# A change to a kernel

A Trainium2 kernel in raw Bass. Each change is traced through the code before it is run; then its result is given, and at the end why.

## The kernel

This version passes the check below. Parts that the changes do not touch are left out, as marked.

~~~python
from contextlib import ExitStack
import numpy as np
import concourse.bass as bass
from concourse import mybir
ALU = mybir.AluOpType
ACT = mybir.ActivationFunctionType
F32 = mybir.dt.float32
BF16 = mybir.dt.bfloat16
F32R = mybir.dt.float32r
U32 = mybir.dt.uint32
AX_X = mybir.AxisListType.X
P = 128
T = 2048
NT = T // P
CH = 512
NC_ = T // CH
TPC = CH // P
EPS = 1e-5
# ... lines 19 to 21 left out
DI, DS, DCONV, DTR = 256, 16, 4, 8
ND = DI // P
E1, I1, GROUPS, TOPG, TOP1 = 16, 64, 4, 2, 4
SCALING = 2.5
LEVELS = 7
class Line:
    def __init__(self, sem):
        self.sem, self.n = sem, 0
    def mark(self, ins):
        self.n += 1
        ins.then_inc(self.sem, 1)
    def wait(self, eng):
        eng.wait_ge(self.sem, self.n)
    def after(self, eng, ins):
        self.mark(ins)
        self.wait(eng)
class Core:
    def __init__(self, nc, ctx):
        self.nc, self.ctx = nc, ctx
        self.w = {}
        self.stage_sems = []
        self.dve_line = Line(self.sem("dve_line"))
        self.act_line = Line(self.sem("act_line"))
    def sem(self, name):
        self.stage_sems.append(self.nc.alloc_semaphore(name=name))
        return self.stage_sems[-1]
    def sb(self, name, shape, dt=F32):
        return self.ctx.enter_context(self.nc.sbuf_tensor(name, shape, dt))
# ... lines 50 to 53 left out
def tile_of(a, t):
    return a[:, t * P:(t + 1) * P]
class LayerNorm:
    def __init__(self, core, ctx, name, src, out, outT, gain=None, shift=None, banks=(0, 1), high=None):
        nc = core.nc
        self.core, self.src, self.out, self.outT = core, src, out, outT
        self.high = high
        self.gain, self.shift, self.banks = gain, shift, banks
        def sb(n, shape):
            return ctx.enter_context(nc.sbuf_tensor(f"{name}_{n}", shape, F32))
        self.stats = sb("stats", [P, NT, 6])
        self.mv = sb("mv", [P, NT, 2])
        self.veps = sb("veps", [P, NT])
        self.root = sb("root", [P, NT])
        self.warm = sb("warm", [P, 1])
# ... lines 69 to 71 left out
        self.rstd = sb("rstd", [P, NT])
        self.var_ready = core.sem(f"{name}_var_ready")
        self.rooted = core.sem(f"{name}_rooted")
        self.normed = core.sem(f"{name}_normed")
        self.turned = core.sem(f"{name}_turned")
        self.T_ready = core.sem(f"{name}_T_ready")
    def vector(self, dve, after_norm=lambda i: None, after_stats=lambda i: None):
        nc, line = self.core.nc, self.core.dve_line
        for i, part in enumerate(self.parts):
# ... lines 81 to 100 left out
    def scalar(self, act, after_root=lambda i: None):
        nc = self.core.nc
        self.core.act_line.after(act, nc.scalar.activation(self.warm[:], self.core.one[:], ACT.Sqrt))
        for i, part in enumerate(self.parts):
            act.wait_ge(self.var_ready, i + 1)
            nc.scalar.activation(self.root[:, part], self.veps[:, part], ACT.Sqrt).then_inc(self.rooted, 1)
            after_root(i)
            if self.outT is not None:
                self.copy_turned(act, range(part.start // TPC, part.stop // TPC))
    def copy_turned(self, act, chunks):
        nc = self.core.nc
        for c in chunks:
            act.wait_ge(self.turned, c + 1)
            bank = self.core.ps[:, self.banks[c % 2], :]
# ... lines 115 to 123 left out
    def tensor(self, pe, then=lambda c: None):
        nc, core = self.core.nc, self.core
        for c in range(NC_):
            if c >= 2:
                pe.wait_ge(self.T_ready, c - 1)
            for k in range(TPC):
                pe.wait_ge(self.normed, c * TPC + k + 1)
                last = nc.tensor.transpose(core.ps[:, self.banks[c % 2], k * P:(k + 1) * P],
                                           self.out[:, c * TPC + k, :], core.ident[:])
            last.then_inc(self.turned, 1)
            for done in {0: (0,), 1: (), NC_ - 1: (NC_ - 2, NC_ - 1)}.get(c, (c - 1,)):
                then(done)
class SplitRows:
    def __init__(self, core, ctx, tag, units, width):
        nc = core.nc
        self.core = core
        self.x_high = ctx.enter_context(nc.sbuf_tensor(f"{tag}_x_high", [P, T], F32R))
        self.x_low = ctx.enter_context(nc.sbuf_tensor(f"{tag}_x_low", [P, T], F32R))
        self.w_high = ctx.enter_context(nc.sbuf_tensor(f"{tag}_w_high", [P, units, width], F32R))
        self.w_low = ctx.enter_context(nc.sbuf_tensor(f"{tag}_w_low", [P, units, width], F32R))
        self.x_cut = core.sem(f"{tag}_x_cut")
        self.w_rounded = core.sem(f"{tag}_w_rounded")
        self.w_cut = core.sem(f"{tag}_w_cut")
    def round_weight(self, u, weight):
        self.core.nc.scalar.copy(self.w_high[:, u, :], weight).then_inc(self.w_rounded, 1)
    def cut_weight(self, dve, u, weight):
        dve.wait_ge(self.w_rounded, u + 1)
        self.core.nc.vector.tensor_tensor(self.w_low[:, u, :], weight, self.w_high[:, u, :].bitcast(F32),
                                          ALU.subtract).then_inc(self.w_cut, 1)
    def cut_rows(self, dve, c, ln):
        dve.wait_ge(ln.T_ready, c + 1)
        cols = slice(c * CH, (c + 1) * CH)
        self.core.nc.vector.tensor_tensor(self.x_low[:, cols], self.core.xnT[:, cols],
                                          self.x_high[:, cols].bitcast(F32), ALU.subtract).then_inc(self.x_cut, 1)
    def matmul(self, bank, u, cols, chunk):
        nc = self.core.nc
# ... lines 160 to 165 stand in the diff
    NPART, KROWS = 3, 6 * HD
    HALF = P // 2
    ROWS = HALF + KROWS + NPART
    QPARTS = ((0, 3), (0, 2), (0, 1))
    KTIMES = (3, 2, 1)
    RING = 4
# ... lines 172 to 176 left out
    S_BANK, S_RING, O_BANK = 4, 3, 7
    VROWS = 2 * HD
    with ExitStack() as ctx:
        def sb(name, shape, dt=F32):
            return ctx.enter_context(nc.sbuf_tensor(name, shape, dt))
        xn, xnT = core.xn, core.xnT
        ln = LayerNorm(core, ctx, "ln_a", core.x, xn, xnT)
# ... lines 184 to 188 left out
        probs = sb("probs", [P, RING, T])
# ... lines 190 to 238 left out
        block = ctx.enter_context(nc.Block())
# ... lines 240 to 465 left out
            def body(j, units, first=False):
                for us in range(units):
                    if us % NT == 2 and not (first and us == 2):
                        evacuate(j * NBUF + (us // NT - 1))
                    unit(j, us, first and us < RING)
# ... lines 471 to 476 left out
        def _(dve):
# ... lines 478 to 481 left out
            for which in range(2):
                base = 3 * NC_ * which
                for step in range(3):
                    for c in range(NC_):
                        cols = slice(c * CH, (c + 1) * CH)
                        rest, (p0, p1, p2) = whole[which][:, cols], (parts[:, which, p, cols] for p in range(NPART))
                        if step == 0:
                            dve.wait_ge(first_parts, which * NC_ + c + 1)
                            ins = nc.vector.tensor_tensor(rest, rest, p0, ALU.subtract)
# ... lines 491 to 532 left out
    nc, line = core.nc, core.dve_line
    ne = scores.shape[-1]
    kth = top8[:, :, k - 1:k].to_broadcast([P, NT, ne])
    line.mark(nc.vector.tensor_tensor(work["gt"][:], scores, kth, ALU.is_gt))
    line.after(dve, nc.vector.tensor_tensor(work["eq"][:], scores, kth, ALU.is_equal))
    line.mark(nc.vector.tensor_tensor_scan(out=work["nth"][:].rearrange("p t e -> p (t e)"),
                                           data0=keep[:].rearrange("p t e -> p (t e)"),
                                           data1=work["eq"][:].rearrange("p t e -> p (t e)"),
                                           initial=0.0, op0=ALU.mult, op1=ALU.add))
    line.after(dve, nc.vector.tensor_reduce(work["above"][:], work["gt"][:], AX_X, ALU.add))
    line.after(dve, nc.vector.tensor_scalar(work["room"][:], work["above"][:], -1.0, float(k), ALU.mult, ALU.add))
    line.after(dve, nc.vector.tensor_tensor(work["nth"][:], work["nth"][:],
                                            work["room"][:].unsqueeze(2).to_broadcast([P, NT, ne]), ALU.is_le))
    line.after(dve, nc.vector.tensor_tensor(work["nth"][:], work["nth"][:], work["eq"][:], ALU.mult))
    line.after(dve, nc.vector.tensor_tensor(work["sel"][:], work["gt"][:], work["nth"][:], ALU.add))
# ... lines 548 to 550 left out
    UNITS = E0 * NH
    UP, DOWN = 0, 4
    with ExitStack() as ctx:
        def sb(name, shape, dt=F32):
            return ctx.enter_context(nc.sbuf_tensor(f"{tag}_{name}", shape, dt))
        cut = SplitRows(core, ctx, tag, E0, 2 * H0)
        ln = LayerNorm(core, ctx, f"ln_{tag}", core.x, core.xn, core.xnT, banks=(4, 5), high=cut.x_high)
        xnT = core.xnT
        AHEAD = 4
        scores = sb("scores", [P, NT, E0])
        top8 = sb("top8", [P, NT, 8])
        keep = sb("keep", [P, NT, E0])
        work = {n: sb(n, [P, NT, E0]) for n in ("gt", "eq", "nth", "sel")}
        work.update({n: sb(n, [P, NT]) for n in ("above", "room")})
        expd = sb("expd", [P, NT, E0])
        probs = sb("probs", [P, NT, E0])
        total = sb("total", [P, NT])
        gate = [sb(f"gate{i}", [P, CH]) for i in range(2)]
        hidden = [sb(f"hidden{i}", [P, NH, CH]) for i in range(2)]
        scored = core.sem(f"{tag}_scored")
        exp_in = core.sem(f"{tag}_exp_in")
        exp_out = core.sem(f"{tag}_exp_out")
        up_done = core.sem(f"{tag}_up")
        gate_done = core.sem(f"{tag}_gate")
        hidden_done = core.sem(f"{tag}_hidden")
        down_done = core.sem(f"{tag}_down")
        added = core.sem(f"{tag}_added")
        block = ctx.enter_context(nc.Block())
# ... lines 579 to 581 left out
            def up(j, u, chunk):
                e, half = u // NH, u % NH
                if isinstance(j, int) and half == 0:
                    pe.wait_ge(cut.w_cut, e + 1)
                if not (isinstance(j, int) and u < 2):
                    pe.wait_ge(hidden_done, j * UNITS + (u - 1))
                for k in range(2):
                    col = (k * NH + half) * P
                    cut.matmul(core.ps[:, UP + 2 * (u % 2) + k, :], e, slice(col, col + P), chunk).then_inc(up_done, 1)
# ... lines 591 to 600 left out
            def body(j, chunk):
                for e in range(E0):
                    for half in range(NH):
                        if e or not isinstance(j, int):
                            up(j, e * NH + half, chunk)
                    if e:
                        down(j, e - 1)
                down(j, E0 - 1)
# ... lines 609 to 626 left out
            def silu(j, units):
                for u in units:
                    act.wait_ge(up_done, j * (2 * UNITS) + (2 * u + 1))
                    if not (isinstance(j, int) and u < 2):
                        act.wait_ge(hidden_done, j * UNITS + (u - 1))
                    nc.scalar.activation(gate[u % 2][:], core.ps[:, UP + 2 * (u % 2), :], ACT.Silu).then_inc(gate_done, 1)
# ... lines 633 to 647 left out
            def multiply(j, u):
                dve.wait_ge(gate_done, j * UNITS + (u + 1))
                dve.wait_ge(up_done, j * (2 * UNITS) + (2 * u + 2))
                e = u // NH
                if not (isinstance(j, int) and e < 2) and u % NH == 0:
                    dve.wait_ge(down_done, j * E0 + (e - 1))
                nc.vector.tensor_tensor(hidden[e % 2][:, u % NH, :], gate[u % 2][:], core.ps[:, UP + 2 * (u % 2) + 1, :],
                                        ALU.mult).then_inc(hidden_done, 1)
# ... lines 656 to 660 left out
            def cut_rows(i):
                if i:
                    cut.cut_rows(dve, 0, ln)
# ... lines 664 to 677 left out
            line.after(dve, nc.vector.tensor_tensor(expd[:], expd[:], work["sel"][:], ALU.mult))
# ... lines 679 to 711 left out
        def sb(name, shape, dt=F32):
            return ctx.enter_context(nc.sbuf_tensor(f"s_{name}", shape, dt))
        delta = [sb(f"delta{d}", [P, T]) for d in range(ND)]
        xn2 = delta[0][:].rearrange("p (t d) -> p t d", d=P)
        xnT = core.xnT
# ... lines 717 to 721 left out
        xs = [sb(f"xs{d}", [P, T]) for d in range(ND)]
# ... lines 723 to 774 left out
        UNITS = DS * ND
        block = ctx.enter_context(nc.Block())
# ... lines 777 to 785 left out
            def body(j, cols):
                for s in range(DS):
                    if not (isinstance(j, int) and s < B_RING):
                        sp.wait_ge(dbx_done, j * UNITS + (s - B_RING + 1) * ND)
                    sp.dma_start(b_rows[s % B_RING][:],
                                 b_dram[s:s + 1, cols].to_broadcast([P, CH])).then_inc(b_loaded[s % B_RING], 16)
# ... lines 792 to 1062 left out
def linear_attention(core):
    nc, w = core.nc, core.w
    SCALE = float(HD) ** -0.5 / P
    with ExitStack() as ctx:
        def sb(name, shape, dt=F32):
            return ctx.enter_context(nc.sbuf_tensor(f"l_{name}", shape, dt))
        ln = LayerNorm(core, ctx, "ln_l", core.x, core.xn, core.xnT)
        xnT = core.xnT
# ... lines 1071 to 1088 left out
        turned = core.sem("l_turned")
# ... lines 1090 to 1096 left out
        added = core.sem("l_added")
        bias_added = core.sem("l_bias")
        block = ctx.enter_context(nc.Block())
        @block.gpsimd
        def _(pool):
            core.loaded(pool, "bo")
            pool.wait_ge(ln.normed, NT)
            for t in range(NT):
                nc.gpsimd.tensor_tensor(core.x[:, t, :], core.x[:, t, :], w["bo"][:], ALU.add).then_inc(bias_added, 1)
# ... lines 1106 to 1155 left out
        def _(act):
# ... lines 1157 to 1175 left out
        def _(dve):
# ... lines 1177 to 1181 left out
            for g in range(NC_):
                dve.wait_ge(qv_done, 2 * g + 1)
                src = core.ps[:, 6, :].rearrange("p (k d) -> p k d", d=P)
                cols = slice(g * TPC, (g + 1) * TPC)
                line.after(dve, nc.vector.tensor_reduce(q_max[:, cols], src, AX_X, ALU.max))
                nc.vector.tensor_tensor(q_tok[:, cols, :], src, q_max[:, cols].unsqueeze(2).to_broadcast([P, TPC, P]),
                                        ALU.subtract).then_inc(q_shifted, 1)
            for g in range(NC_):
                dve.wait_ge(q_exp, g + 1)
                cols = slice(g * TPC, (g + 1) * TPC)
                line.mark(nc.vector.tensor_reduce(q_sum[:, cols], q_tok[:, cols, :], AX_X, ALU.add))
            line.wait(dve)
            line.after(dve, nc.vector.reciprocal(q_sum[:], q_sum[:]))
            dve.wait_ge(k_exp, 1)
            line.after(dve, nc.vector.reciprocal(k_max[:], k_sum[:]))
# ... lines 1197 to 1202 left out
            for t in range(NT):
                if t % TPC == 0:
                    dve.wait_ge(out_done, t // TPC + 1)
                nc.vector.scalar_tensor_tensor(out=core.x[:, t, :],
                                               in0=core.ps[:, 4 + t // TPC, (t % TPC) * P:(t % TPC + 1) * P],
                                               scalar=q_sum[:, t:t + 1], in1=core.x[:, t, :],
                                               op0=ALU.mult, op1=ALU.add).then_inc(added, 1)
            dve.wait_ge(added, NT)
def experts_top4(core, tag):
    nc, w = core.nc, core.w
# ... lines 1213 to 1397 stand in the diff
        def sb(name, shape, dt=F32):
            return ctx.enter_context(nc.sbuf_tensor(f"g_{name}", shape, dt))
        ln = LayerNorm(core, ctx, "ln_g", core.x, core.xn, core.xnT)
        xnT = core.xnT
        qT = sb("qT", [P, T])
        fT = sb("fT", [P, T])
# ... lines 1404 to 1409 left out
        gate = sb("gate", [P, NT, P])
# ... lines 1411 to 1414 left out
        o_gated, o_normed, o_T = core.xn, k_tok, kd[0]
        ln_o = LayerNorm(core, ctx, "ln_go", o_gated, o_normed, o_T[:], w["ln_w"][:], None)
# ... lines 1417 to 1425 left out
        turned = core.sem("g_turned")
# ... lines 1427 to 1432 left out
        added = core.sem("g_added")
        block = ctx.enter_context(nc.Block())
# ... lines 1435 to 1441 left out
        def _(pool):
# ... lines 1443 to 1453 left out
        def _(pe):
# ... lines 1455 to 1457 left out
            for name in ("lg", "q", "g1", "v", "gate"):
                for c in range(NC_):
# ... lines 1460 to 1465 left out
                    bank = core.ps[:, 4 + n % 4, :]
# ... lines 1467 to 1556 left out
        def _(dve):
# ... lines 1558 to 1566 left out
            def take(step):
                for g in range(NC_):
# ... lines 1569 to 1571 left out
                    if step == 0:
                        ins = nc.vector.tensor_tensor(dst, src, core.ident[:].unsqueeze(1).to_broadcast([P, TPC, P]),
# ... lines 1574 to 1606 left out
            for t in range(1, NT):
# ... lines 1608 to 1612 left out
                else:
                    dve.wait_ge(state_done, t - 1)
                    ins = nc.vector.scalar_tensor_tensor(out=states[:, t, :], in0=states[:, t - 1, :],
# ... lines 1616 to 1670 left out
def constants():
# ... lines 1672 to 1677 left out
    earlier = np.tril(np.ones((GROUPS, GROUPS), np.float32), -1)
    return {"pick": pick, "masks": np.stack(masks, 1).astype(np.int32),
            "earlier": np.broadcast_to(earlier.reshape(1, -1), (P, GROUPS * GROUPS))}
def stack(nc, x, out, weights, ident, stages):
    with ExitStack() as ctx:
        core = Core(nc, ctx)
        core.ps = ctx.enter_context(nc.psum_tensor("ps", [P, 8, CH], F32))
        core.x = core.sb("x_res", [P, NT, P])
        core.xn = core.sb("xn", [P, NT, P])
        core.xnT = core.sb("xnT", [P, T])
        core.ident = core.sb("ident", [P, P])
        core.one = core.sb("one", [P, 1])
        core.o_zeroed = core.sem("o_zeroed")
        x_loaded, out_stored = core.sem("x_loaded"), core.sem("out_stored")
        w_loaded = {}
        for name, ap in weights.items():
            core.w[name] = core.sb(f"w_{name}", list(ap.shape), ap.dtype)
            w_loaded[name] = core.sem(f"loaded_{name}")
        def loaded(eng, *names):
            for n in names:
                eng.wait_ge(w_loaded[n], 16)
# ... lines 1699 to 1701 left out
        core.loaded = loaded
        core.load_weights = load_weights
        with nc.Block() as block:
            @block.vector
            def _(dve):
                core.dve_line.after(dve, nc.vector.memset(core.one[:], 1.0))
            @block.sync
            def _(sp):
                sp.dma_start(core.ident[:], ident).then_inc(x_loaded, 16)
                sp.dma_start(core.x[:], x[0].rearrange("(t p) d -> p t d", p=P)).then_inc(x_loaded, 16)
# ... lines 1712 to 1718 stand in the diff
            @block.sync
            def _(sp):
                sp.dma_start(out[0].rearrange("(t p) d -> p t d", p=P), core.x[:]).then_inc(out_stored, 16)
                sp.wait_ge(out_stored, 16)
                for name in weights:
                    sp.wait_ge(w_loaded[name], 16)
STAGES = ((softmax_attention,), (experts_top2, "e1"), (selective_scan,), (experts_top2, "e2"),
          (linear_attention,), (experts_top4, "m1"), (gated_linear_attention,), (experts_top4, "m2"))
def kernel(**inputs):
# ... lines 1728 to 1731 left out
    def given(name, a):
        a = np.ascontiguousarray(a)
        arrays[name] = a
        return nc.dram_tensor(name, a.shape, mybir.dt.from_np(a.dtype), kind="ExternalInput").ap()
    x = given("x_dram", inputs["L0_attn_a_x"])
    ident = given("ident_dram", np.eye(P, dtype=np.float32))
    for name, (source, layout) in WEIGHTS.items():
        sources = (source,) if isinstance(source, str) else source
# ... lines 1740 to 1742 left out
    out = nc.dram_tensor("out_dram", (1, T, P), F32, kind="ExternalOutput").ap()
# ... lines 1744 to 1746 left out
~~~

## The check

Each version is built for the chip and then run in the instruction-level simulator with its race detector on. The run must end, and the outputs must be finite and agree with the reference within bounds. A version can fail by a data race, a semaphore race, a deadlock, NaN or inf, wrong values, a read of memory that it has not written, or a refusal by the build. The simulator fills memory that was never written with NaN and refuses most reads of bytes that still belong to an earlier tile.

## Change 1, to the kernel above

~~~diff
--- before.py
+++ after.py
@@ -160,6 +160,68 @@
         nc.tensor.matmul(bank, self.w_high[:, u, cols], self.x_high[:, chunk], start=True, stop=False)
         nc.tensor.matmul(bank, self.w_low[:, u, cols], self.x_high[:, chunk], start=False, stop=False)
         return nc.tensor.matmul(bank, self.w_high[:, u, cols], self.x_low[:, chunk], start=False, stop=True)
+class ChunkNorm:
+    def __init__(self, core, ctx, name, src, out, outT, bank, high, low):
+        nc = core.nc
+        self.core, self.src, self.out, self.outT = core, src, out, outT
+        self.bank, self.high, self.low = bank, high, low
+        def sb(n, shape):
+            return ctx.enter_context(nc.sbuf_tensor(f"{name}_{n}", shape, F32))
+        self.stats = sb("stats", [P, NT, 6])
+        self.mv = sb("mv", [P, NT, 2])
+        self.veps = sb("veps", [P, NT])
+        self.power = sb("power", [P, TPC])
+        self.rstd = sb("rstd", [P, NT])
+        self.power_set = core.sem(f"{name}_power_set")
+        self.var_ready = core.sem(f"{name}_var_ready")
+        self.rooted = core.sem(f"{name}_rooted")
+        self.normed = core.sem(f"{name}_normed")
+        self.turned = core.sem(f"{name}_turned")
+        self.high_ready = core.sem(f"{name}_high_ready")
+        self.T_ready = core.sem(f"{name}_T_ready")
+        self.x_cut = core.sem(f"{name}_x_cut")
+    def stat_rows(self, dve, c):
+        nc, line = self.core.nc, self.core.dve_line
+        tiles = range(c * TPC, (c + 1) * TPC)
+        for t in tiles:
+            line.mark(nc.vector.bn_stats(self.stats[:, t, :], self.src[:, t, :]))
+        line.wait(dve)
+        for t in tiles:
+            line.mark(nc.vector.bn_aggr(self.mv[:, t, :], self.stats[:, t, :]))
+        line.wait(dve)
+        part = slice(c * TPC, (c + 1) * TPC)
+        nc.vector.tensor_scalar(self.veps[:, part], self.mv[:, part, 1], EPS, None, ALU.add).then_inc(self.var_ready, 1)
+    def set_power(self, pool):
+        self.core.nc.gpsimd.memset(self.power[:], -0.5).then_inc(self.power_set, 1)
+        pool.wait_ge(self.power_set, 1)
+    def root(self, pool, c):
+        part = slice(c * TPC, (c + 1) * TPC)
+        pool.wait_ge(self.var_ready, c + 1)
+        self.core.nc.gpsimd.tensor_tensor(self.rstd[:, part], self.veps[:, part], self.power[:],
+                                          ALU.pow).then_inc(self.rooted, 1)
+    def norm_rows(self, dve, c):
+        dve.wait_ge(self.rooted, c + 1)
+        for t in range(c * TPC, (c + 1) * TPC):
+            self.core.nc.vector.tensor_scalar(self.out[:, t, :], self.src[:, t, :], self.mv[:, t, 0:1],
+                                              self.rstd[:, t:t + 1], ALU.subtract, ALU.mult).then_inc(self.normed, 1)
+    def turn(self, pe, c):
+        nc, core = self.core.nc, self.core
+        for k in range(TPC):
+            pe.wait_ge(self.normed, c * TPC + k + 1)
+            last = nc.tensor.transpose(core.ps[:, self.bank, k * P:(k + 1) * P], self.out[:, c * TPC + k, :],
+                                       core.ident[:])
+        last.then_inc(self.turned, 1)
+    def copy_turned(self, act, c):
+        nc = self.core.nc
+        act.wait_ge(self.turned, c + 1)
+        bank, cols = self.core.ps[:, self.bank, :], slice(c * CH, (c + 1) * CH)
+        nc.scalar.copy(self.high[:, cols], bank).then_inc(self.high_ready, 1)
+        nc.scalar.copy(self.outT[:, cols], bank).then_inc(self.T_ready, 1)
+    def cut_rows(self, dve, c):
+        cols = slice(c * CH, (c + 1) * CH)
+        dve.wait_ge(self.high_ready, c + 1)
+        self.core.nc.vector.tensor_tensor(self.low[:, cols], self.core.ps[:, self.bank, :],
+                                          self.high[:, cols].bitcast(F32), ALU.subtract).then_inc(self.x_cut, 1)
 def softmax_attention(core):
     nc, w = core.nc, core.w
     SCALE = float(HD) ** -0.5
@@ -1213,185 +1275,321 @@
     PAIRS = E1 // 2
     UNITS = PAIRS + 1
     PG = E1 // GROUPS
-    UP, DOWN, S_BANK = 0, 4, 7
+    SETS, P_RING = 3, 6
+    DOWN, SCRATCH = 2 * SETS, 2 * SETS + 1
+    LAST = NC_ * UNITS
     with ExitStack() as ctx:
         def sb(name, shape, dt=F32):
             return ctx.enter_context(nc.sbuf_tensor(f"{tag}_{name}", shape, dt))
-        ln = LayerNorm(core, ctx, f"ln_{tag}", core.x, core.xn, core.xnT, banks=(4, 5))
+        cut = SplitRows(core, ctx, tag, UNITS, 2 * P)
         xnT = core.xnT
+        ln = ChunkNorm(core, ctx, f"ln_{tag}", core.x, core.xn, xnT, SCRATCH, cut.x_high, cut.x_low)
         scores = sb("scores", [P, NT, E1])
         choice = sb("choice", [P, NT, E1])
         tmp_scores = sb("tmp_scores", [P, NT, E1])
         top8 = sb("top8", [P, NT, 8])
-        keep = sb("keep", [P, NT, E1])
-        work = {n: sb(n, [P, NT, E1]) for n in ("gt", "eq", "nth", "sel")}
-        work.update({n: sb(n, [P, NT]) for n in ("above", "room")})
-        hi = sb("hi", [P, NT * GROUPS, 2])
-        lo = sb("lo", [P, NT * GROUPS, 2])
-        g_best = sb("g_best", [P, NT * GROUPS])
-        g_next = sb("g_next", [P, NT * GROUPS])
-        g_low = sb("g_low", [P, NT * GROUPS])
-        g_beats = sb("g_beats", [P, NT * GROUPS, GROUPS])
-        g_ties = sb("g_ties", [P, NT * GROUPS, GROUPS])
-        g_rank = sb("g_rank", [P, NT * GROUPS])
-        probs = sb("probs", [P, NT, E1 + 1])
-        total = sb("total", [P, NT])
-        gate = [sb(f"gate{i}", [P, CH]) for i in range(2)]
-        hidden = [sb(f"hidden{i}", [P, CH]) for i in range(2)]
+        keep = sb("keep", [P, TPC, E1])
+        gt, eq, nth, sel = (sb(n, [P, TPC, E1]) for n in ("gt", "eq", "nth", "sel"))
+        above, room, total = (sb(n, [P, TPC]) for n in ("above", "room", "total"))
+        hi, lo = (sb(n, [P, TPC * GROUPS, 2]) for n in ("hi", "lo"))
+        g_best, g_next, g_low, g_rank = (sb(n, [P, TPC * GROUPS]) for n in ("g_best", "g_next", "g_low", "g_rank"))
+        g_beats, g_ties = (sb(n, [P, TPC, GROUPS, GROUPS]) for n in ("g_beats", "g_ties"))
+        probs = sb("probs", [P, NT, E1])
+        probsT = sb("probsT", [E1, CH])
+        spread = [sb(f"spread{i}", [P, CH]) for i in range(P_RING)]
+        gate = [sb(f"gate{i}", [P, CH]) for i in range(SETS)]
+        hidden = [sb(f"hidden{i}", [P, CH]) for i in range(SETS)]
+        warm = sb("warm", [P, 1])
+        pd = nc.dram_tensor(f"{tag}_probs_dram", (NC_, E1, CH), F32).ap()
         scored = core.sem(f"{tag}_scored")
         tanh_done = core.sem(f"{tag}_tanh")
+        probs_ready = core.sem(f"{tag}_probs_ready")
+        probs_turned = core.sem(f"{tag}_probs_turned")
+        probs_copied = core.sem(f"{tag}_probs_copied")
+        probs_stored = core.sem(f"{tag}_probs_stored")
+        spread_loaded = [core.sem(f"{tag}_spread_loaded{i}") for i in range(P_RING)]
         up_done = core.sem(f"{tag}_up")
         gate_done = core.sem(f"{tag}_gate")
+        scaled = core.sem(f"{tag}_scaled")
         hidden_done = core.sem(f"{tag}_hidden")
         down_done = core.sem(f"{tag}_down")
         added = core.sem(f"{tag}_added")
         block = ctx.enter_context(nc.Block())
-        def experts(u):
-            return 2 if u < PAIRS else 1
-        ADDS = (2 * PAIRS + 1) * TPC
+        def rows_of(u):
+            return P if u else I1
+        @block.sync
+        def _(sp):
+            for c in range(NC_):
+                sp.wait_ge(probs_copied, c + 1)
+                sp.dma_start(pd[c], probsT[:]).then_inc(probs_stored, 16)
+                sp.wait_ge(probs_stored, 16 * (c + 1))
+                for pair in range(PAIRS):
+                    m = c * PAIRS + pair
+                    if m >= P_RING:
+                        sp.wait_ge(scaled, m - P_RING + 1)
+                    for i in range(2):
+                        sp.dma_start(spread[m % P_RING][i * I1:(i + 1) * I1, :],
+                                     pd[c, 2 * pair + i:2 * pair + i + 1, :].to_broadcast([I1, CH])).then_inc(
+                                         spread_loaded[m % P_RING], 16)
+        @block.gpsimd
+        def _(pool):
+            ln.set_power(pool)
+            ln.root(pool, 0)
+            ln.root(pool, 1)
+            for g in range(LAST):
+                c, u = g // UNITS, g % UNITS
+                if u:
+                    m = c * PAIRS + u - 1
+                    pool.wait_ge(gate_done, g + 1)
+                    pool.wait_ge(spread_loaded[m % P_RING], 32 * (m // P_RING + 1))
+                    nc.gpsimd.tensor_tensor(gate[g % SETS][:], gate[g % SETS][:], spread[m % P_RING][:],
+                                            ALU.mult).then_inc(scaled, 1)
+                if u == 7 and c + 2 < NC_:
+                    ln.root(pool, c + 2)
         @block.tensor
         def _(pe):
-            core.loaded(pe, "gate1", "w_up1", "w_down1", "sh_up", "sh_down")
-            def up(j, u, chunk):
-                if not (isinstance(j, int) and u < 2):
-                    pe.wait_ge(hidden_done, j * UNITS + (u - 1))
+            def score(c):
+                pe.wait_ge(ln.T_ready, c + 1)
+                if c:
+                    pe.wait_ge(ln.x_cut, c + 1)
+                bank = SCRATCH if c else DOWN
+                for k in range(TPC):
+                    last = nc.tensor.matmul(core.ps[:, bank, k * E1:(k + 1) * E1], tile_of(xnT, c * TPC + k),
+                                            w["gate1"][:], start=True, stop=True)
+                last.then_inc(scored, 1)
+            def turn_probs(c):
+                pe.wait_ge(probs_ready, c + 1)
+                if c == 0:
+                    pe.wait_ge(ln.x_cut, 1)
+                for k in range(TPC):
+                    last = nc.tensor.transpose(core.ps[0:E1, SCRATCH, k * P:(k + 1) * P], probs[:, c * TPC + k, :],
+                                               core.ident[:])
+                last.then_inc(probs_turned, 1)
+            def up(g):
+                c, u = g // UNITS, g % UNITS
+                cols = slice(c * CH, (c + 1) * CH)
+                if g >= SETS:
+                    pe.wait_ge(hidden_done, g - SETS + 1)
+                if u == 0:
+                    pe.wait_ge(ln.x_cut, c + 1)
+                if c == 0:
+                    pe.wait_ge(cut.w_cut, 1 + (u + 1) // 2)
                 for k in range(2):
-                    weight = w["w_up1"][:, u, k, :] if u < PAIRS else w["sh_up"][:, k, :]
-                    nc.tensor.matmul(core.ps[:, UP + 2 * (u % 2) + k, :], weight, chunk,
-                                     start=True, stop=True).then_inc(up_done, 1)
-            def down(j, u):
-                pe.wait_ge(hidden_done, j * UNITS + (u + 1))
-                if isinstance(j, int) and u == 1:
+                    cut.matmul(core.ps[:, 2 * (g % SETS) + k, :], u, slice(k * P, (k + 1) * P), cols).then_inc(up_done, 1)
+            def down(g):
+                c, u = g // UNITS, g % UNITS
+                pe.wait_ge(hidden_done, g + 1)
+                if u == 0 and c == 0:
                     pe.wait_ge(tanh_done, 1)
-                elif not isinstance(j, int) or u > 1:
-                    pe.wait_ge(added, j * ADDS + max(u - 1, 0) * 2 * TPC)
+                elif u == 0:
+                    pe.wait_ge(added, c)
                 for k in range(TPC):
-                    for i in range(experts(u)):
-                        part = slice(I1 * i, I1 * (i + 1))
-                        weight = w["w_down1"][part, u, :] if u < PAIRS else w["sh_down"][:]
-                        last = nc.tensor.matmul(core.ps[:, DOWN + 2 * (u % 2) + i, k * P:(k + 1) * P],
-                                                hidden[u % 2][part, k * P:(k + 1) * P], weight, start=True, stop=True)
+                    weight = w["w_down1"][:, u - 1, :] if u else w["sh_down"][:]
+                    last = nc.tensor.matmul(core.ps[:, DOWN, k * P:(k + 1) * P],
+                                            hidden[g % SETS][0:rows_of(u), k * P:(k + 1) * P], weight,
+                                            start=u == 0, stop=u == UNITS - 1)
                 last.then_inc(down_done, 1)
-            def body(j, chunk):
-                for u in range(UNITS):
-                    if u >= 2 or not isinstance(j, int):
-                        up(j, u, chunk)
-                    if u:
-                        down(j, u - 1)
-                down(j, UNITS - 1)
-            def start(c):
-                pe.wait_ge(ln.T_ready, c + 1)
-                for t in range(c * TPC, (c + 1) * TPC):
-                    last = nc.tensor.matmul(core.ps[:, S_BANK, t * E1:(t + 1) * E1], tile_of(xnT, t), w["gate1"][:],
-                                            start=True, stop=True)
-                if c == 0:
-                    for u in range(2):
-                        up(0, u, xnT[:, 0:CH])
-                if c == NC_ - 1:
-                    last.then_inc(scored, 1)
-            ln.tensor(pe, start)
-            body(0, xnT[:, 0:CH])
-            with pe.Fori(1, NC_) as j:
-                body(j, xnT[:, bass.ds(j * CH, CH)])
+            core.loaded(pe, "gate1", "w_down1", "sh_down")
+            ln.turn(pe, 0)
+            score(0)
+            up(0)
+            turn_probs(0)
+            for g in range(1, SETS):
+                up(g)
+            for g in range(LAST):
+                c, u = g // UNITS, g % UNITS
+                if g == 1:
+                    pe.wait_ge(probs_copied, 1)
+                    ln.turn(pe, 1)
+                    score(1)
+                if u == 7 and c + 1 < NC_:
+                    turn_probs(c + 1)
+                if u == 8 and c + 2 < NC_:
+                    pe.wait_ge(probs_copied, c + 2)
+                    ln.turn(pe, c + 2)
+                if u == 0 and c and c + 1 < NC_:
+                    score(c + 1)
+                down(g)
+                if g + SETS < LAST:
+                    up(g + SETS)
         @block.scalar
         def _(act):
-            def silu(j, units):
-                for u in units:
-                    act.wait_ge(up_done, j * (2 * UNITS) + (2 * u + 1))
-                    if not (isinstance(j, int) and u < 2):
-                        act.wait_ge(hidden_done, j * UNITS + (u - 1))
-                    nc.scalar.activation(gate[u % 2][:], core.ps[:, UP + 2 * (u % 2), :],
-                                         ACT.Silu).then_inc(gate_done, 1)
-            ln.scalar(act)
-            act.wait_ge(scored, 1)
-            nc.scalar.activation(scores[:], core.ps[:, S_BANK, 0:NT * E1].rearrange("p (t e) -> p t e", e=E1),
-                                 ACT.Tanh, scale=0.5).then_inc(tanh_done, 1)
-            silu(0, range(UNITS))
-            with act.Fori(1, NC_) as j:
-                silu(j, range(UNITS))
+            def tanh(c):
+                act.wait_ge(scored, c + 1)
+                bank = SCRATCH if c else DOWN
+                nc.scalar.activation(scores[:, c * TPC:(c + 1) * TPC, :],
+                                     core.ps[:, bank, 0:TPC * E1].rearrange("p (t e) -> p t e", e=E1),
+                                     ACT.Tanh, scale=0.5).then_inc(tanh_done, 1)
+            def silu(g):
+                u = g % UNITS
+                act.wait_ge(up_done, 2 * g + 1)
+                if g >= SETS:
+                    act.wait_ge(hidden_done, g - SETS + 1)
+                nc.scalar.activation(gate[g % SETS][0:rows_of(u), :], core.ps[0:rows_of(u), 2 * (g % SETS), :],
+                                     ACT.Silu).then_inc(gate_done, 1)
+            def copy_probs(c):
+                act.wait_ge(probs_turned, c + 1)
+                if c:
+                    act.wait_ge(probs_stored, 16 * c)
+                nc.scalar.copy(probsT[:], core.ps[0:E1, SCRATCH, :]).then_inc(probs_copied, 1)
+            core.act_line.after(act, nc.scalar.activation(warm[:], core.one[:], ACT.Silu))
+            core.loaded(act, "w_up1")
+            core.loaded(act, "sh_up")
+            nc.scalar.copy(cut.w_high[:, 0, :], w["sh_up"][:].rearrange("p k d -> p (k d)")).then_inc(cut.w_rounded, 1)
+            for i in range(PAIRS // 2):
+                nc.scalar.copy(cut.w_high[:, 1 + 2 * i:3 + 2 * i, :],
+                               w["w_up1"][:, 2 * i:2 * i + 2, :, :].rearrange("p u k d -> p u (k d)")).then_inc(
+                                   cut.w_rounded, 1)
+            ln.copy_turned(act, 0)
+            tanh(0)
+            for g in range(LAST):
+                c, u = g // UNITS, g % UNITS
+                silu(g)
+                if g == 0:
+                    copy_probs(0)
+                if g == SETS:
+                    ln.copy_turned(act, 1)
+                    tanh(1)
+                if u == 0 and c:
+                    copy_probs(c)
+                if u == 1 and c and c + 1 < NC_:
+                    ln.copy_turned(act, c + 1)
+                if u == 2 and c and c + 1 < NC_:
+                    tanh(c + 1)
         @block.vector
         def _(dve):
             line = core.dve_line
-            def multiply(j, u):
-                dve.wait_ge(gate_done, j * UNITS + (u + 1))
-                dve.wait_ge(up_done, j * (2 * UNITS) + (2 * u + 2))
-                if not (isinstance(j, int) and u < 2):
-                    dve.wait_ge(down_done, j * UNITS + (u - 1))
-                nc.vector.tensor_tensor(hidden[u % 2][:], gate[u % 2][:],
-                                        core.ps[:, UP + 2 * (u % 2) + 1, :], ALU.mult).then_inc(hidden_done, 1)
+            def multiply(g):
+                c, u = g // UNITS, g % UNITS
+                rows = slice(0, rows_of(u))
+                if u:
+                    dve.wait_ge(scaled, c * PAIRS + u)
+                else:
+                    dve.wait_ge(gate_done, g + 1)
+                dve.wait_ge(up_done, 2 * g + 2)
+                if g >= SETS:
+                    dve.wait_ge(down_done, g - SETS + 1)
+                nc.vector.tensor_tensor(hidden[g % SETS][rows, :], gate[g % SETS][rows, :],
+                                        core.ps[rows, 2 * (g % SETS) + 1, :], ALU.mult).then_inc(hidden_done, 1)
+            def add(c):
+                dve.wait_ge(down_done, (c + 1) * UNITS)
+                xs = core.x[:, c * TPC:(c + 1) * TPC, :]
+                nc.vector.tensor_tensor(xs, xs, core.ps[:, DOWN, :].rearrange("p (k d) -> p k d", d=P),
+                                        ALU.add).then_inc(added, 1)
+            def cut_shared():
+                dve.wait_ge(cut.w_rounded, 1)
+                nc.vector.tensor_tensor(cut.w_low[:, 0, :], w["sh_up"][:].rearrange("p k d -> p (k d)"),
+                                        cut.w_high[:, 0, :].bitcast(F32), ALU.subtract).then_inc(cut.w_cut, 1)
+            def cut_weights():
+                for i in range(PAIRS // 2):
+                    dve.wait_ge(cut.w_rounded, i + 2)
+                    nc.vector.tensor_tensor(cut.w_low[:, 1 + 2 * i:3 + 2 * i, :],
+                                            w["w_up1"][:, 2 * i:2 * i + 2, :, :].rearrange("p u k d -> p u (k d)"),
+                                            cut.w_high[:, 1 + 2 * i:3 + 2 * i, :].bitcast(F32),
+                                            ALU.subtract).then_inc(cut.w_cut, 1)
+            def rate_groups(c):
+                part = slice(c * TPC, (c + 1) * TPC)
+                if c == 0:
+                    core.loaded(dve, "e_bias", "earlier")
+                dve.wait_ge(tanh_done, c + 1)
+                line.after(dve, nc.vector.tensor_scalar(scores[:, part, :], scores[:, part, :], 0.5, 0.5, ALU.mult, ALU.add))
+                line.after(dve, nc.vector.tensor_tensor(choice[:, part, :], scores[:, part, :],
+                                                        w["e_bias"][:].unsqueeze(1).to_broadcast([P, TPC, E1]), ALU.add))
+                quads = choice[:, part, :].rearrange("p t (g i k) -> p (t g) i k", g=GROUPS, k=2)
+                line.mark(nc.vector.tensor_tensor(hi[:], quads[:, :, :, 0], quads[:, :, :, 1], ALU.max))
+                line.after(dve, nc.vector.tensor_tensor(lo[:], quads[:, :, :, 0], quads[:, :, :, 1], ALU.min))
+                line.mark(nc.vector.tensor_tensor(g_best[:], hi[:, :, 0], hi[:, :, 1], ALU.max))
+                line.mark(nc.vector.tensor_tensor(g_next[:], hi[:, :, 0], hi[:, :, 1], ALU.min))
+                line.after(dve, nc.vector.tensor_tensor(g_low[:], lo[:, :, 0], lo[:, :, 1], ALU.max))
+                line.after(dve, nc.vector.tensor_tensor(g_next[:], g_next[:], g_low[:], ALU.max))
+                line.after(dve, nc.vector.tensor_tensor(g_best[:], g_best[:], g_next[:], ALU.add))
+            def rank_groups(c):
+                best = g_best[:].rearrange("p (t g) -> p t g", g=GROUPS)
+                other = best.unsqueeze(2).to_broadcast([P, TPC, GROUPS, GROUPS])
+                mine = best.unsqueeze(3).to_broadcast([P, TPC, GROUPS, GROUPS])
+                line.mark(nc.vector.tensor_tensor(g_beats[:], other, mine, ALU.is_gt))
+                line.after(dve, nc.vector.tensor_tensor(g_ties[:], other, mine, ALU.is_equal))
+                earlier = w["earlier"][:].unsqueeze(1).to_broadcast([P, TPC, GROUPS * GROUPS])
+                ties = g_ties[:].rearrange("p t g h -> p t (g h)")
+                line.after(dve, nc.vector.tensor_tensor(ties, ties, earlier, ALU.mult))
+                line.after(dve, nc.vector.tensor_tensor(g_beats[:], g_beats[:], g_ties[:], ALU.add))
+                line.after(dve, nc.vector.tensor_reduce(g_rank[:], g_beats[:].rearrange("p t g h -> p (t g) h"), AX_X,
+                                                        ALU.add))
+                line.after(dve, nc.vector.tensor_scalar(g_rank[:], g_rank[:], float(TOPG), None, ALU.is_lt))
+            def find_best(c):
+                part = slice(c * TPC, (c + 1) * TPC)
+                line.after(dve, nc.vector.tensor_tensor(
+                    tmp_scores[:, part, :].rearrange("p t (g k) -> p (t g) k", g=GROUPS),
+                    choice[:, part, :].rearrange("p t (g k) -> p (t g) k", g=GROUPS),
+                    g_rank[:].unsqueeze(2).to_broadcast([P, TPC * GROUPS, PG]), ALU.mult))
+                for t in range(c * TPC, (c + 1) * TPC):
+                    line.mark(nc.vector.max(top8[:, t, :], tmp_scores[:, t, :]))
+                line.wait(dve)
+                kth = top8[:, part, TOP1 - 1:TOP1].to_broadcast([P, TPC, E1])
+                line.mark(nc.vector.tensor_tensor(gt[:], tmp_scores[:, part, :], kth, ALU.is_gt))
+                line.after(dve, nc.vector.tensor_tensor(eq[:], tmp_scores[:, part, :], kth, ALU.is_equal))
+            def select(c):
+                line.mark(nc.vector.tensor_tensor_scan(out=nth[:].rearrange("p t e -> p (t e)"),
+                                                       data0=keep[:].rearrange("p t e -> p (t e)"),
+                                                       data1=eq[:].rearrange("p t e -> p (t e)"),
+                                                       initial=0.0, op0=ALU.mult, op1=ALU.add))
+                line.after(dve, nc.vector.tensor_reduce(above[:], gt[:], AX_X, ALU.add))
+                line.after(dve, nc.vector.tensor_scalar(room[:], above[:], -1.0, float(TOP1), ALU.mult, ALU.add))
+                line.after(dve, nc.vector.tensor_tensor(nth[:], nth[:], room[:].unsqueeze(2).to_broadcast([P, TPC, E1]),
+                                                        ALU.is_le))
+                line.after(dve, nc.vector.tensor_tensor(nth[:], nth[:], eq[:], ALU.mult))
+                line.after(dve, nc.vector.tensor_tensor(sel[:], gt[:], nth[:], ALU.add))
+            def weigh(c):
+                part = slice(c * TPC, (c + 1) * TPC)
+                line.after(dve, nc.vector.tensor_tensor(gt[:], scores[:, part, :], sel[:], ALU.mult))
+                line.after(dve, nc.vector.tensor_reduce(total[:], gt[:], AX_X, ALU.add))
+                line.after(dve, nc.vector.tensor_scalar(total[:], total[:], 1e-20, 1.0 / SCALING, ALU.add, ALU.mult))
+                line.after(dve, nc.vector.reciprocal(total[:], total[:]))
+                nc.vector.tensor_tensor(probs[:, part, :], gt[:], total[:].unsqueeze(2).to_broadcast([P, TPC, E1]),
+                                        ALU.mult).then_inc(probs_ready, 1)
             line.after(dve, nc.vector.memset(keep[:], 1.0))
             line.mark(nc.vector.memset(keep[:, :, 0:1], 0.0))
-            line.mark(nc.vector.memset(probs[:, :, E1:E1 + 1], 1.0))
-            ln.vector(dve)
-            core.loaded(dve, "e_bias", "earlier")
-            dve.wait_ge(tanh_done, 1)
-            line.after(dve, nc.vector.tensor_scalar(scores[:], scores[:], 0.5, 0.5, ALU.mult, ALU.add))
-            line.after(dve, nc.vector.tensor_tensor(choice[:], scores[:],
-                                                    w["e_bias"][:].unsqueeze(1).to_broadcast([P, NT, E1]), ALU.add))
-            quads = choice[:].rearrange("p t (g i k) -> p (t g) i k", g=GROUPS, k=2)
-            line.mark(nc.vector.tensor_tensor(hi[:], quads[:, :, :, 0], quads[:, :, :, 1], ALU.max))
-            line.after(dve, nc.vector.tensor_tensor(lo[:], quads[:, :, :, 0], quads[:, :, :, 1], ALU.min))
-            line.mark(nc.vector.tensor_tensor(g_best[:], hi[:, :, 0], hi[:, :, 1], ALU.max))
-            line.mark(nc.vector.tensor_tensor(g_next[:], hi[:, :, 0], hi[:, :, 1], ALU.min))
-            line.after(dve, nc.vector.tensor_tensor(g_low[:], lo[:, :, 0], lo[:, :, 1], ALU.max))
-            line.after(dve, nc.vector.tensor_tensor(g_next[:], g_next[:], g_low[:], ALU.max))
-            line.after(dve, nc.vector.tensor_tensor(g_best[:], g_best[:], g_next[:], ALU.add))
-            mine = g_best[:].unsqueeze(2).to_broadcast([P, NT * GROUPS, GROUPS])
-            for g in range(GROUPS):
-                of_group = g_best[:].rearrange("p (t g) -> p t g", g=GROUPS)
-                mine = of_group[:, :, g:g + 1].to_broadcast([P, NT, GROUPS])
-                beats = g_beats[:].rearrange("p (t g) h -> p t g h", g=GROUPS)[:, :, g, :]
-                ties = g_ties[:].rearrange("p (t g) h -> p t g h", g=GROUPS)[:, :, g, :]
-                line.mark(nc.vector.tensor_tensor(beats, of_group, mine, ALU.is_gt))
-                line.mark(nc.vector.tensor_tensor(ties, of_group, mine, ALU.is_equal))
-            line.wait(dve)
-            earlier = w["earlier"][:].unsqueeze(1).to_broadcast([P, NT, GROUPS * GROUPS])
-            ties = g_ties[:].rearrange("p (t g) h -> p t (g h)", g=GROUPS)
-            line.after(dve, nc.vector.tensor_tensor(ties, ties, earlier, ALU.mult))
-            line.after(dve, nc.vector.tensor_tensor(g_beats[:], g_beats[:], g_ties[:], ALU.add))
-            line.after(dve, nc.vector.tensor_reduce(g_rank[:], g_beats[:], AX_X, ALU.add))
-            line.after(dve, nc.vector.tensor_scalar(g_rank[:], g_rank[:], float(TOPG), None, ALU.is_lt))
-            line.after(dve, nc.vector.tensor_tensor(
-                tmp_scores[:].rearrange("p t (g k) -> p (t g) k", g=GROUPS),
-                choice[:].rearrange("p t (g k) -> p (t g) k", g=GROUPS),
-                g_rank[:].unsqueeze(2).to_broadcast([P, NT * GROUPS, PG]), ALU.mult))
-            for u in range(2):
-                multiply(0, u)
-            for t in range(NT):
-                line.mark(nc.vector.max(top8[:, t, :], tmp_scores[:, t, :]))
-            line.wait(dve)
-            pick_top(core, dve, tmp_scores[:], top8, keep, work, TOP1)
-            line.after(dve, nc.vector.tensor_tensor(work["gt"][:], scores[:], work["sel"][:], ALU.mult))
-            line.after(dve, nc.vector.tensor_reduce(total[:], work["gt"][:], AX_X, ALU.add))
-            line.after(dve, nc.vector.tensor_scalar(total[:], total[:], 1e-20, None, ALU.add))
-            line.after(dve, nc.vector.reciprocal(total[:], total[:]))
-            line.after(dve, nc.vector.tensor_scalar(total[:], total[:], SCALING, None, ALU.mult))
-            line.after(dve, nc.vector.tensor_tensor(probs[:, :, 0:E1], work["gt"][:],
-                                                    total[:].unsqueeze(2).to_broadcast([P, NT, E1]), ALU.mult))
-            def add(j, u):
-                for i in range(experts(u)):
-                    e = 2 * u + i
-                    if i == 0:
-                        dve.wait_ge(down_done, j * UNITS + (u + 1))
-                    for k in range(TPC):
-                        if e:
-                            dve.wait_ge(added, j * ADDS + ((e - 1) * TPC + k + 1))
-                        t = j * TPC + k
-                        xs = core.x[:, bass.ds(t, 1), :].rearrange("p t d -> p (t d)")
-                        nc.vector.scalar_tensor_tensor(out=xs, in0=core.ps[:, DOWN + 2 * (u % 2) + i, k * P:(k + 1) * P],
-                                                       scalar=probs[:, bass.ds(t, 1), e], in1=xs,
-                                                       op0=ALU.mult, op1=ALU.add).then_inc(added, 1)
-            def body(j):
-                for u in range(UNITS):
-                    if u >= 2 or not isinstance(j, int):
-                        multiply(j, u)
-                    if u:
-                        add(j, u - 1)
-                add(j, UNITS - 1)
-            body(0)
-            with dve.Fori(1, NC_) as j:
-                body(j)
-            dve.wait_ge(added, NC_ * ADDS)
+            ln.stat_rows(dve, 0)
+            ln.norm_rows(dve, 0)
+            cut_shared()
+            ln.cut_rows(dve, 0)
+            rate_groups(0)
+            rank_groups(0)
+            find_best(0)
+            select(0)
+            weigh(0)
+            multiply(0)
+            cut_weights()
+            ln.stat_rows(dve, 1)
+            ln.norm_rows(dve, 1)
+            ln.cut_rows(dve, 1)
+            for g in range(LAST):
+                c, u = g // UNITS, g % UNITS
+                if g:
+                    multiply(g)
+                if u == 0 and c:
+                    add(c - 1)
+                if c + 1 < NC_:
+                    if u == 1:
+                        rate_groups(c + 1)
+                    elif u == 2:
+                        rank_groups(c + 1)
+                    elif u == 3:
+                        find_best(c + 1)
+                    elif u == 4:
+                        select(c + 1)
+                    elif u == 5:
+                        dve.wait_ge(probs_ready, c + 1)
+                        weigh(c + 1)
+                if c + 2 < NC_:
+                    if u == 6:
+                        ln.stat_rows(dve, c + 2)
+                    elif u == 7:
+                        ln.norm_rows(dve, c + 2)
+                    elif u == 8:
+                        ln.cut_rows(dve, c + 2)
+            add(NC_ - 1)
+            dve.wait_ge(added, NC_)
 def gated_linear_attention(core):
     nc, w = core.nc, core.w
     with ExitStack() as ctx:
@@ -1712,7 +1910,7 @@
                 sp.wait_ge(x_loaded, 32)
         core.stage_sems = []
         for i, (build, *args) in enumerate(stages):
-            if i == len(STAGES) // 2 - 1:
+            if i in (3, 6):
                 core.clear_sems()
             build(core, *args)
         with nc.Block() as block:
~~~

### Trace

1. The hunks in order.
   - New class `ChunkNorm`: per-chunk statistics, the root on the Pool engine by `ALU.pow`, one PSUM bank, and semaphores `power_set`, `var_ready`, `rooted`, `normed`, `turned`, `high_ready`, `T_ready`, `x_cut`.
   - `experts_top4`: banks 0-5 become three up/gate sets, with DOWN = 6 and SCRATCH = 7. The F32R split covers 9 units. Probabilities go through DRAM `pd` to the `spread` ring of 6. Down products accumulate in one bank over u = 0..8.
   - All five engine programs of that stage are rewritten as static loops over LAST = 36.
   - `stack`: `core.clear_sems()` runs at i = 3 and i = 6, before only at 3.

2. Shapes. `w_high[:, 0, :]` is 256 wide and takes `sh_up` as `(k d)`. The old code used `sh_up[:, k, :]` for a full `core.ps[:, ...]` output, so d = 128 and the sizes agree. `w_down1[:, u - 1, :]` has 128 rows for two experts against `hidden[...][0:128]`. Unit 0 uses 64 rows on both sides, since the old code paired `sh_down[:]` with hidden rows 0:64. Shapes close.

3. Weight semaphores. `w_rounded` reaches 5 (one shared, four double units). `up` waits on `w_cut` for 1 + (u+1)//2: u=0 for 1, u=1 and 2 for 2, u=8 for 5. The cuts are posted in that order, so this closes.

4. Can the start deadlock? PE runs turn(0), score(0), up(0), turn_probs(0), up(1), up(2). DVE reaches `weigh(0)` from `tanh_done` 1, and ACT posts that after `scored` 1. `multiply(0)` takes `gate_done` 1 and `up_done` 2. DVE then cuts weights, norms chunk 1 and waits for `high_ready` 2, which ACT posts after silu(3). silu(3) needs up(3), issued after down(0), which needs `hidden_done` 1. That is posted. PE at g=1 has `probs_copied` 1 and `normed` 8, so `turned` reaches 2. No cycle.

5. Middle trip. DVE g=5 posts `probs_ready` 2, and PE g=7 turns the probabilities. ACT g=9 copies them after silu(9), whose up(9) came at PE g=6. PE g=8 waits `probs_copied` 2, then turn(2). DVE at g=8 waits `high_ready` 3 from ACT g=10, whose up(10) came at PE g=7 on `hidden_done` 8. PE g=9 then scores on `T_ready` 3 and `x_cut` 3. At the end, turn_probs(3) is at g=25 and copy_probs(3) at ACT g=27. `add(3)` waits `down_done` 36, which down(35) posts. No cycle.

6. The rings. Spread slot m % 6 is reloaded after `scaled` m-5, which is the multiply of m-6. Its two DMAs give 32 per round, and the Pool wait is `32 * (m // P_RING + 1)`, the full count, with no later load in flight on that semaphore. `probsT` is rewritten only after `probs_stored` 16c. `pd` is read only after `probs_stored` 16(c+1). Gate slot g % 3 is rewritten after `hidden_done` g-2, and hidden slot g % 3 after `down_done` g-2. `multiply` waits `scaled` c*8+u, after the Pool's in-place product. All close.

7. Does bank 7 have a collision? `copy_turned` posts `high_ready`, then issues a second read of the same bank for `outT`. DVE `cut_rows` waits only for `high_ready` and reads bank 7. The two reads are unordered. The Trainium skill's PSUM page says ScalarE and VectorE reads of one bank and quadrant at once collide on the chip. No byte is written, however, so it is a race only if the detector counts read against read. The printed code does not settle that. It remains a hardware hazard and a possible B. Writes to bank 7 are ordered: score(c) waits for both `T_ready` and `x_cut`, and turn_probs(0) waits for `x_cut` 1.

8. Bank 6. score(0) writes it, tanh(0) reads it, and down(0) waits `tanh_done` 1. For c > 0, down at u=0 waits `added` c. Order closes, so the accumulation flags come next.

9. Is the accumulation in bank 6 right? The lines are `for k in range(TPC)` with output `core.ps[:, DOWN, k * P:(k + 1) * P]` and `start=u == 0, stop=u == UNITS - 1`. Four groups share one 2 KiB bank and all four quadrants, and they are open together from u=0 to u=8. By the Trainium skill's PSUM page, a first-in-group matmul clears the written bits of the whole bank over the quadrants it writes, whichever columns it names.
   - u=0, k=0: clears the bank, sets bits on columns 0-127.
   - u=0, k=1: clears the bank again, columns 0-127 included, sets 128-255.
   - u=0, k=2: only 256-383 stay set.
   - u=0, k=3: only 384-511 stay set.
   - u=1, k=0, start False: the bits on 0-127 are clear, so the matmul overwrites. The shared expert's product is lost for that tile. k=1 and k=2 do the same.
   - u=1, k=3: the bits are set, so it adds properly.
   - u=2..8: all bits are set and all columns add.

10. Could something set those bits back between u=0 and u=1? The PE work between down(0) and down(1) is up(3), turn(1) and score(1), in banks 0, 1 and 7. For chunk 1, between down(9) and down(10), it is up(12) in banks 0 and 1. Nothing touches bank 6. So in every chunk, three tiles of four miss the shared expert's contribution, which carries weight 1 (the removed `probs[:, :, E1:E1 + 1]` memset to 1.0). The values stay finite, because the overwritten data is replaced by valid products.

11. The contrast inside `cut.matmul`: its three matmuls write the same full bank, and only the first has start True, so it accumulates properly. The score and transpose groups in a shared bank are single matmuls, and nothing later adds onto them. Those close.

12. Arithmetic of the routing. `other` varies over h and `mine` over g, the same comparison as the old loop. `(total + 1e-20) * (1/2.5)` followed by reciprocal gives 2.5/total. `keep` zeroes column 0 of each tile's scan. Equal to before. The power operand is -0.5 on variance plus EPS, which is positive, so no NaN arises. The Trainium skill does not say whether pow is accepted on Pool, so some doubt about the build remains.

13. Space and semaphores. The stage adds about 34 KiB for the split and 12 KiB for `spread`. The full total cannot be formed with the weight shapes left out. The body of `clear_sems` is left out. The second clear goes with the larger number of semaphores, and nothing printed contradicts it.

14. Weighing. The lost first product in bank 6 is certain on every schedule and affects both `experts_top4` stages. The unordered ACT/DVE reads of bank 7 rank second, as a failure only if the detector flags reads. No cycle was found in the waits. The forecast is wrong values.

Verdict before the run: it gives wrong values (chance of passing: 12 in 100).

### Result

The version failed with a data race.

~~~text
PsumBankConflict: PSUM bank conflict (core 0): DVE READ(ps) and the earlier Activation READ(ps) both use PSUM bank 7, partitions 0-31, and nothing orders them: the earlier instruction is Activation instruction #1528 and engine DVE is only synchronized with Activation instructions through #1527.
Prior Instruction I-11836 : ACT TensorCopy out=[dt.float32@xnT_set:[[2048, 128], [1, 512]]] in=[dt.float32@ps_set+3584:[[4096, 128], [1, 512]]]  update:S[ln_m1_T_ready]++1
Current Instruction I-11994 : DVE TensorTensor wait:S[ln_m1_high_ready]>=1 out=[dt.float32r@m1_x_low_set:[[2048, 128], [1, 512]]] in=[dt.float32@ps_set+3584:[[4096, 128], [1, 512]], dt.float32@m1_x_high_set:[[2048, 128], [1, 512]]] op=AluOpType.subtract  update:S[ln_m1_x_cut]++1
~~~

## Trying a fix

Step 7 found this: ACT #1528 is the `outT` copy posting `ln_m1_T_ready`, while DVE's `high_ready` wait reaches only #1527. `cut_rows` needs `T_ready` too; waiting there keeps the PSUM source. Separately, step 9's lost sums in bank 6 need one clearing matmul per chunk.

~~~diff
--- before.py
+++ after.py
@@ -221,4 +221,5 @@
         cols = slice(c * CH, (c + 1) * CH)
         dve.wait_ge(self.high_ready, c + 1)
+        dve.wait_ge(self.T_ready, c + 1)
         self.core.nc.vector.tensor_tensor(self.low[:, cols], self.core.ps[:, self.bank, :],
                                           self.high[:, cols].bitcast(F32), ALU.subtract).then_inc(self.x_cut, 1)
@@ -1388,5 +1389,5 @@
                     last = nc.tensor.matmul(core.ps[:, DOWN, k * P:(k + 1) * P],
                                             hidden[g % SETS][0:rows_of(u), k * P:(k + 1) * P], weight,
-                                            start=u == 0, stop=u == UNITS - 1)
+                                            start=u == 0 and k == 0, stop=u == UNITS - 1)
                 last.then_inc(down_done, 1)
             core.loaded(pe, "gate1", "w_down1", "sh_down")
~~~

ACT posts `T_ready` after its second copy without a further wait, so DVE's read is ordered and no cycle is added. In bank 6 only u=0, k=0 clears the bits; k=1 to 3 then overwrite their own columns and later units add. The remaining risks are a builder or simulator that wants `start` on each column group, and faults in left-out lines that the first stop hid. A pass is the likelier outcome. Chance of passing: 66 in 100.

The patched version stopped with an error in the simulator.

~~~text
RuntimeError: I-11474: start=False matmul into ps outside an open accumulation group in that PSUM bank (none started, already stopped, or the data belongs to another group): missing start=True?
~~~

### A second try, on top of the first

The run shows no bank 7 conflict, so the first fault appears cured. The first patch fell short in bank 6: it opened one group for the bank but left `stop=u == UNITS - 1` on all four tiles. The message names no line. Counting instructions and waits back from `I-11836` in the first message puts `I-11474` likely in `down(8)`, near k=1; `down(0)` lies over 100 earlier. There k=0 has stopped the group, so k=1, with start False, finds it "already stopped". The start belongs to u=0, k=0, so the stop must belong to u=8, `k == TPC - 1`. The Trainium skill's PSUM page gives the last-matmul flag no effect on the chip; the bookkeeping needs it once, at the end. `cut.matmul` already stops once, on its third product.

~~~diff
--- before.py
+++ after.py
@@ -1389,5 +1389,5 @@
                     last = nc.tensor.matmul(core.ps[:, DOWN, k * P:(k + 1) * P],
                                             hidden[g % SETS][0:rows_of(u), k * P:(k + 1) * P], weight,
-                                            start=u == 0 and k == 0, stop=u == UNITS - 1)
+                                            start=u == 0 and k == 0, stop=u == UNITS - 1 and k == TPC - 1)
                 last.then_inc(down_done, 1)
             core.loaded(pe, "gate1", "w_down1", "sh_down")
~~~

Each chunk now has one open group in bank 6, from u=0, k=0 to u=8, k=3. `down_done` reaches the count that `add` waits for only with that last matmul, so the read follows the stop. No wait or allocation changes. The risks are that the simulator ties the group to the columns of its start, which the instruction count speaks against, and faults in later chunks or left-out lines. A pass is likely. Chance of passing: 80 in 100.

The patched version passed the check.

The pass confirms both repairs together under the simulator; the patched version was not run on a chip. It cures the bank 7 fault. The overlap given up is DVE's subtraction beside the `outT` copy, which the bank could not allow; the kept `high_ready` wait is now redundant. The first patched run had the start condition without the stop condition, and stopped. No run had the new wait without a flag change, and none showed the wrong sums of step 9. The placing of `I-11474` in `down(8)` remains an inference from counting.

## Why change 1 failed

The Trainium skill's PSUM page decides: two engines may not access one bank and quadrant at once, reads included. It measured ScalarE and VectorE reads together raising `PSUM_COLLISION`, mostly with wrong data. Before the change, `SplitRows.cut_rows` waited for `T_ready` and read `core.xnT` in SBUF. In bank 6, every down product had `start=True, stop=True`; four tiles accumulating side by side in one bank, all open at once and without a memset to 0.0 first, need one opening, issued first, and here, for the simulator's bookkeeping, one closing, issued last.

The trace in hindsight. Step 7 found the exact pair and called it a hardware hazard, but left open whether the check counts it: "No byte is written, however, so it is a race only if the detector counts read against read." The detector does count it. The rule goes by bank and quadrant, not by bytes written, and the page that the step had just cited includes reads against reads. The false step is step 14, which ranked the pair below the accumulation fault and forecast wrong values. Step 1 says that all five engine programs are rewritten as loops over `LAST`; the removed code has only the tensor, scalar and vector programs, and the added sync program loops over `NC_` and `PAIRS`.

Steps 9 and 10 agree with the skill page: `start=u == 0` clears the whole bank for each k. No run reached a comparison of values with those flags. In the patched version k=0 clears once, and k=1 to 3 find clear bits and overwrite. Step 9 quotes the stop flag but does not weigh it: with one group for the bank, the simulator's bookkeeping also wants one stop.

The doubt in step 12 about `ALU.pow` on Pool is settled for this check by the pass.

To carry over. When two engines access one PSUM bank in the same quadrant, check that a wait orders every pair of their accesses, reads against reads included. Here the semaphore that DVE waited for was posted by the first of ACT's two reads, which left the second unordered.
